# A change to a kernel

A Trainium2 kernel in Tile for eight cores. Each change is traced through the code before it is run; then its result is given, and at the end why.

## The inputs

From the reference program:

~~~python
kernel_name = 'mk_early_fusion_d2_tok_img256_r4_f450c7'
~~~

The reference program's inputs, by name, type and shape, before any split over the cores:

~~~text
x: bfloat16 [8, 64, 128, 64]
txt: bfloat16 [8, 32, 64]
L0_tok_W: bfloat16 [64, 1152]
L0_attn_w_qkv: bfloat16 [64, 192]
L0_attn_b_qkv: bfloat16 [192]
L0_attn_w_out: bfloat16 [64, 64]
L0_attn_b_out: bfloat16 [64]
L0_ffn_gate_w: bfloat16 [64, 16]
L0_ffn_gate_b: bfloat16 [16]
L0_ffn_w1: bfloat16 [16, 64, 128]
L0_ffn_b1: bfloat16 [16, 128]
L0_ffn_w2: bfloat16 [16, 128, 64]
L0_ffn_b2: bfloat16 [16, 64]
L0_ffn_gamma: bfloat16 [64]
L0_ffn_beta: bfloat16 [64]
L1_attn_E: bfloat16 [64, 256]
L1_attn_Dx: bfloat16 [256, 64]
L1_attn_Dy: bfloat16 [256, 64]
L1_ffn_Wg: bfloat16 [8, 64]
L1_ffn_bg: bfloat16 [8]
L1_ffn_W1: bfloat16 [8, 256, 64]
L1_ffn_b1: bfloat16 [8, 256]
L1_ffn_W2: bfloat16 [8, 64, 256]
L1_ffn_b2: bfloat16 [8, 64]
~~~

## The kernel

This version passes the check below.

~~~python
import numpy as np
import ml_dtypes
from concourse import mybir
import concourse.bass as bass
F32 = mybir.dt.float32
BF16 = mybir.dt.bfloat16
ACT = mybir.ActivationFunctionType
ALU = mybir.AluOpType
EPS = 1e-5
T = 1056
NT = 9
SAFE = 87.5
def input_shard_spec():
    b8 = (("core_a", "core_b", "hbm"), None, None)
    return {"x": b8 + (None,), "txt": b8}
def kernel(tc, ins, outs):
    nc = tc.nc
    out = outs[0]
    bfnp = ml_dtypes.bfloat16
    t = np.arange(16)[None, :]
    f = np.arange(9)[:, None]
    dft = np.concatenate([np.cos(2 * np.pi * t * f / 16) / 4, -np.sin(2 * np.pi * t * f / 16) / 4], 0)
    hi = dft.astype(bfnp).astype(np.float32)
    lo = (dft - hi)
    dft2 = np.concatenate([hi, lo], 0)
    dft2 = dft2.reshape(36, 2, 2, 4).transpose(0, 2, 1, 3).reshape(36, 16).astype(bfnp)
    s_ = np.arange(128)[:, None]
    tau = np.arange(256)[None, :]
    m0 = np.where(tau > s_, 0.97 ** (np.maximum(tau - 1 - s_, 0).astype(np.float64)), 0.0).astype(bfnp)
    c_dft = nc.inline_tensor(np.ascontiguousarray(dft2), name="c_dft")
    c_mask = nc.inline_tensor(np.ascontiguousarray(m0), name="c_mask")
    dct = np.broadcast_to(0.97 ** np.arange(256, dtype=np.float64), (128, 256)).astype(bfnp)
    dcs = (0.97 ** (255 - np.arange(256, dtype=np.float64))).reshape(2, 128).T.astype(np.float32)
    c_dct = nc.inline_tensor(np.ascontiguousarray(dct), name="c_dct")
    c_dcs = nc.inline_tensor(np.ascontiguousarray(dcs), name="c_dcs")
    c_idf = nc.inline_tensor(np.eye(128, dtype=np.float32), name="c_idf")
    c_idb = nc.inline_tensor(np.eye(128).astype(bfnp), name="c_idb")
    c_cen = nc.inline_tensor((np.eye(64) - 1.0 / 64).astype(bfnp), name="c_cen")
    from contextlib import ExitStack
    with ExitStack() as es:
        cp = es.enter_context(tc.tile_pool(name="const", bufs=1))
        wp = es.enter_context(tc.tile_pool(name="work", bufs=2))
        pp = es.enter_context(tc.tile_pool(name="pexp", bufs=3))
        ps = es.enter_context(tc.tile_pool(name="ps", bufs=2, space=bass.MemoryType.PSUM))
        dp = es.enter_context(tc.tile_pool(name="dram", bufs=1, space=bass.MemoryType.DRAM))
        def wk(shape, dt=F32):
            tag = "wk"
            if tail_mode[0]:
                wk_ctr[0] += 1
                tag = ("wk", "sc", "wk", "sc", "wk", "O")[wk_ctr[0] % 6]
            n = {"wk": 3, "sc": 2, "O": 1}[tag]
            p = ps.tile(shape, dt, tag=tag, name=tag, bufs=n)
            used = slots[tag]
            if cur[0] and len(used) >= n:
                cur[0].t = max(cur[0].t, touch.get(used[-n], 0.0) + LAT)
            used.append(p[:].tensor.name)
            return p
        tail_mode = [False]
        wk_ctr = [0]
        slots = {"wk": [], "sc": [], "O": []}
        touch = {}
        cur = [None]
        def scp(shape=(128, 2, 512), dt=F32):
            return ps.tile(list(shape), dt, tag="sc", name="sc", bufs=2)
        nc.scalar.preload_act_table_set("natural_log_exp_and_others")
        x = ins["x"]
        wl = cp.tile([36, 64, 64], BF16, name="wl")
        wsrc = ins["L0_tok_W"].rearrange("o (r c) -> r o c", c=64)
        nc.sync.dma_start(out=wl[0:18], in_=wsrc)
        nc.scalar.dma_start(out=wl[18:36], in_=wsrc)
        dftt = cp.tile([36, 16], BF16, name="dftt")
        nc.gpsimd.dma_start(out=dftt[:], in_=c_dft[:, :])
        X = cp.tile([128, 17, 4, 64], BF16, name="X")
        xs = x[0].rearrange("c (s tp j) v -> tp c s (j v)", tp=2, j=4)
        for q in range(2):
            for tp in range(2):
                eng = nc.sync if tp == 0 else nc.scalar
                eng.dma_start(out=X[tp * 64:(tp + 1) * 64, q * 8:(q + 1) * 8].rearrange("p s j v -> p s (j v)"), in_=xs[tp, :, q * 8:(q + 1) * 8])
        for tp in range(2):
            nc.gpsimd.dma_start(out=X[tp * 64:(tp + 1) * 64, 16], in_=x[0, :, 127:128, :].to_broadcast([64, 4, 64]))
        idf = cp.tile([128, 128], F32, name="idf")
        nc.gpsimd.dma_start(out=idf[:], in_=c_idf[:, :])
        idb = cp.tile([128, 128], BF16, name="idb")
        nc.sync.dma_start(out=idb[:], in_=c_idb[:, :])
        wqkv = cp.tile([65, 192], BF16, name="wqkv")
        nc.sync.dma_start(out=wqkv[0:64], in_=ins["L0_attn_w_qkv"][:, :])
        nc.sync.dma_start(out=wqkv[64:65], in_=ins["L0_attn_b_qkv"][None, :])
        txb = cp.tile([32, 64], BF16, name="txb")
        nc.sync.dma_start(out=txb[:], in_=ins["txt"][0])
        wo = cp.tile([65, 64], BF16, name="wo")
        nc.sync.dma_start(out=wo[0:64], in_=ins["L0_attn_w_out"][:, :])
        nc.sync.dma_start(out=wo[64:65], in_=ins["L0_attn_b_out"][None, :])
        gw0 = cp.tile([65, 16], BF16, name="gw0")
        nc.sync.dma_start(out=gw0[0:64], in_=ins["L0_ffn_gate_w"][:, :])
        nc.sync.dma_start(out=gw0[64:65], in_=ins["L0_ffn_gate_b"][None, :])
        w1a = cp.tile([128, 16, 128], BF16, name="w1a")
        nc.vector.memset(w1a[64:128], 0.0)
        nc.gpsimd.dma_start(out=w1a[0:64], in_=ins["L0_ffn_w1"].rearrange("e h f -> h e f"))
        nc.gpsimd.dma_start(out=w1a[64:65], in_=ins["L0_ffn_b1"][None, :, :])
        w2a = cp.tile([128, 16, 64], BF16, name="w2a")
        nc.gpsimd.dma_start(out=w2a[:], in_=ins["L0_ffn_w2"].rearrange("e f h -> f e h"))
        b2a = cp.tile([16, 64], BF16, name="b2a")
        nc.sync.dma_start(out=b2a[:], in_=ins["L0_ffn_b2"][:, :])
        gb = cp.tile([128, 2, 64], BF16, name="gb")
        nc.sync.dma_start(out=gb[:, 0], in_=ins["L0_ffn_gamma"][:].partition_broadcast(128))
        nc.sync.dma_start(out=gb[:, 1], in_=ins["L0_ffn_beta"][:].partition_broadcast(128))
        Er = cp.tile([64, 256], BF16, name="Er")
        nc.sync.dma_start(out=Er[:], in_=ins["L1_attn_E"][:, :])
        cen = cp.tile([64, 64], BF16, name="cen")
        nc.sync.dma_start(out=cen[:], in_=c_cen[:, :])
        Dr = cp.tile([128, 4, 64], BF16, name="Dr")
        nc.gpsimd.dma_start(out=Dr[:, 0:2], in_=ins["L1_attn_Dx"].rearrange("(k p) d -> p k d", p=128))
        nc.gpsimd.dma_start(out=Dr[:, 2:4], in_=ins["L1_attn_Dy"].rearrange("(k p) d -> p k d", p=128))
        mask = cp.tile([128, 256], BF16, name="mask")
        nc.sync.dma_start(out=mask[:], in_=c_mask[:, :])
        dct = cp.tile([128, 256], BF16, name="dct")
        nc.sync.dma_start(out=dct[:], in_=c_dct[:, :])
        dcs = cp.tile([128, 2], F32, name="dcs")
        nc.sync.dma_start(out=dcs[:], in_=c_dcs[:, :])
        wgr = cp.tile([8, 64], BF16, name="wgr")
        nc.sync.dma_start(out=wgr[:], in_=ins["L1_ffn_Wg"][:, :])
        gw1 = cp.tile([65, 8], BF16, name="gw1")
        nc.sync.dma_start(out=gw1[64:65], in_=ins["L1_ffn_bg"][None, :])
        W1r = cp.tile([128, 16, 64], BF16, name="W1r")
        nc.gpsimd.dma_start(out=W1r[:], in_=ins["L1_ffn_W1"].rearrange("e (k p) d -> p (e k) d", p=128))
        W2r = cp.tile([64, 8, 256], BF16, name="W2r")
        nc.gpsimd.dma_start(out=W2r[:], in_=ins["L1_ffn_W2"].rearrange("e d h -> d e h"))
        w1b = cp.tile([128, 16, 128], BF16, name="w1b")
        nc.vector.memset(w1b[64:128], 0.0)
        nc.sync.dma_start(out=w1b[64:65], in_=ins["L1_ffn_b1"].rearrange("e (k p) -> (e k) p", p=128)[None, :, :])
        b2b = cp.tile([8, 64], BF16, name="b2b")
        nc.sync.dma_start(out=b2b[:], in_=ins["L1_ffn_b2"][:, :])
        epst = cp.tile([128, 4], F32, name="epst")
        nc.vector.memset(epst[:, 0:1], EPS)
        nc.vector.memset(epst[:, 1:2], EPS * EPS)
        onesb = cp.tile([128, 128], BF16, name="onesb")
        nc.vector.memset(onesb[:], 1.0)
        o64 = cp.tile([64, 1], BF16, name="o64")
        nc.vector.memset(o64[:], 1.0 / 64)
        epsr = cp.tile([128, 256], F32, name="epsr")
        nc.gpsimd.memset(epsr[:], 1e-12)
        x1T = cp.tile([104, T], BF16, name="x1T")
        nc.vector.memset(x1T[64:104], 0.0)
        nc.vector.memset(x1T[64:65], 1.0)
        qM = [cp.tile([128, 2, 4, 256], BF16, name="qM%d" % i) for i in range(2)]
        for i in range(2):
            nc.vector.memset(qM[i][:], 0.0)
        negh = cp.tile([128, NT], F32, name="negh")
        nc.vector.memset(negh[:], -0.5)
        ring = [cp.tile([128, 256], BF16, name="ring%d" % i) for i in range(6)]
        for r_ in ring:
            nc.gpsimd.memset(r_[64:128], 0.0)
            nc.gpsimd.memset(r_[64:65], 1.0)
        rings = list(ring)
        pw = wk([128, 64, 8])
        for o in range(64):
            for tp in range(2):
                nc.tensor.matmul(pw[tp * 64:(tp + 1) * 64, o, :], lhsT=wl[:, o, :], rhs=dftt[:, tp * 8:(tp + 1) * 8], start=True, stop=True, skip_group_check=True)
        weff = cp.tile([128, 8, 64], BF16, name="weff")
        pwv = pw[:].rearrange("p o k -> p k o")
        nc.vector.tensor_copy(weff[:, 0:4], pwv[:, 0:4])
        nc.scalar.copy(weff[:, 4:8], pwv[:, 4:8])
        h = cp.tile([128, NT, 64], F32, name="h")
        emb = cp.tile([128, 32, 16], F32, name="emb")
        for vh in range(2):
            pe = wk([128, 16, 16])
            for k in range(8):
                s, jj = k // 4, k % 4
                for g in range(2):
                    v0 = g * 32 + vh * 16
                    nc.tensor.matmul(pe[g * 64:(g + 1) * 64], lhsT=weff[:, k, :], rhs=X[:, s:s + 16, jj, v0:v0 + 16], start=(k == 0), stop=(k == 7), skip_group_check=True)
            (nc.scalar.copy if vh else nc.vector.tensor_copy)(emb[:, vh * 16:(vh + 1) * 16].rearrange("p v n -> p n v"), pe[:])
        pes = [scp([128, 4, 64]) for g in range(2)]
        for g in range(2):
            for r in range(4):
                nc.tensor.transpose(pes[g][:, r], emb[g * 64:(g + 1) * 64, r * 8:(r + 1) * 8, :].rearrange("p v n -> p (v n)"), idf[g * 64:(g + 1) * 64, g * 64:(g + 1) * 64])
        nc.vector.memset(h[:, 8], 0.0)
        nc.vector.tensor_copy(h[0:32, 8], txb[:])
        wqp = cp.tile([104, 2, 2, 4, 32], BF16, name="wqp")
        nc.vector.memset(wqp[:], 0.0)
        nc.vector.memset(wqp[64:65, 1, :, :, 8:9], 1.0)
        nc.vector.tensor_copy(wqp[96:104, 0, :, :, 8], idb[96:104, 96:104].rearrange("p (h g) -> p h g", h=2))
        for a in range(2):
            nc.vector.tensor_copy(wqp[0:65, a, :, :, 0:8], wqkv[:, a * 64:(a + 1) * 64].rearrange("p (h g d) -> p h g d", h=2, g=4))
        vA = cp.tile([128, 8, 8, 9], BF16, name="vA")
        nc.gpsimd.memset(vA[:], 1.0)
        vX = cp.tile([128, 2, 4, 9], BF16, name="vX")
        nc.gpsimd.memset(vX[:], 0.0)
        kX = cp.tile([128, 2, 128], BF16, name="kX")
        nc.gpsimd.memset(kX[:], 0.0)
        for g in range(4):
            nc.gpsimd.memset(vX[32 * g:32 * g + 32, :, g, 8:9], 1.0)
        wsq = cp.tile([65, 128], BF16, name="wsq")
        nc.vector.tensor_tensor(wsq[:], wqkv[:, 0:128], wqkv[:, 0:128], ALU.mult)
        pb = wk([1, 128])
        nc.tensor.matmul(pb[:], lhsT=onesb[0:65, 0:1], rhs=wsq[:], start=True, stop=True)
        fb = cp.tile([1, 18], F32, name="fb")
        nc.vector.tensor_reduce(out=fb[:, 0:16], in_=pb[:].rearrange("p (h d) -> p h d", d=8), axis=mybir.AxisListType.X, op=ALU.add)
        nc.vector.tensor_tensor(fb[:, 0:8], fb[:, 0:8], fb[:, 8:16], ALU.mult)
        nc.vector.tensor_reduce(out=fb[:, 16:17], in_=fb[:, 0:8], axis=mybir.AxisListType.X, op=ALU.max)
        flag = cp.tile([1, 1], mybir.dt.int32, name="flag")
        nc.vector.tensor_scalar(flag[:], fb[:, 16:17], SAFE, None, ALU.is_gt)
        fv = nc.values_load(flag[0:1, 0:1], engines=(mybir.EngineType.PE, mybir.EngineType.DVE), min_val=0, max_val=1)
        def rsq(dst, src, bias):
            P = src.shape[0]
            nc.scalar.activation(dst, src, ACT.Ln, bias=bias[0:P])
            nc.scalar.activation(dst, dst, ACT.Exp, scale=-0.5)
        def rsq_pool(dst, src, eps):
            P, n = src.shape[0], src.shape[1]
            nc.gpsimd.tensor_scalar(dst, src, eps, 1.0, ALU.add, ALU.mult)
            nc.gpsimd.tensor_tensor(dst, dst, negh[0:P, 0:n], ALU.pow)
        def stats(src, P, nt, nm):
            st = wp.tile([128, NT, 6], F32, name="st" + nm)
            mv = wp.tile([128, NT, 2], F32, name="mv" + nm, bufs=4)
            for i in range(nt):
                nc.vector.bn_stats(st[0:P, i], src[0:P, i])
                nc.vector.bn_aggr(mv[0:P, i], st[0:P, i])
            return mv
        def ln(src, P, nt, nm, act=False, dt=BF16):
            mv = stats(src, P, nt, nm)
            r = wp.tile([128, NT], F32, name="r" + nm, bufs=4)
            if act:
                rsq(r[0:P, 0:nt], mv[0:P, 0:nt, 1], epst[:, 0:1])
            else:
                rsq_pool(r[0:P, 0:nt], mv[0:P, 0:nt, 1], EPS)
            o = wp.tile([128, NT, 64], dt, name="ln" + nm)
            for i in range(nt):
                (nc.vector if act or i == 0 else nc.gpsimd).tensor_scalar(o[0:P, i], src[0:P, i], mv[0:P, i, 0:1], r[0:P, i:i + 1], ALU.subtract, ALU.mult)
            return o, mv, r
        def to_T(src, P, nt, dst, D=64, eng=None):
            for i0 in range(0, nt, 4):
                n = min(4, nt - i0)
                p = wk([128, 1024], BF16)
                for i in range(n):
                    nc.tensor.transpose(p[0:D, i * P:(i + 1) * P], src[0:P, i0 + i], idb[0:P, 0:P])
                (eng or nc.vector.tensor_copy)(dst[:, i0 * P:(i0 + n) * P], p[0:D, 0:n * P])
        x1 = cp.tile([128, NT, 64], BF16, name="x1")
        rr = {}
        for src, i0, n, P in ((h[:, 8:9], 8, 1, 32), (pes[0], 0, 4, 128), (pes[1], 4, 4, 128)):
            mv = stats(src, P, n, "1_%d" % i0)
            r = wp.tile([128, NT], F32, name="r1_%d" % i0)
            rsq(r[0:P, 0:n], mv[0:P, 0:n, 1], epst[:, 0:1])
            if i0 == 4:
                nm = wp.tile([128, NT], F32, name="nm_%d" % i0)
                nc.vector.scalar_tensor_tensor(nm[0:P, 0:n], mv[0:P, 0:n, 0], -1.0, r[0:P, 0:n], ALU.mult, ALU.mult)
                for i in range(n):
                    nc.scalar.activation(x1[0:P, i0 + i], src[0:P, i], ACT.Identity, bias=nm[0:P, i:i + 1], scale=r[0:P, i:i + 1])
            else:
                for i in range(n):
                    nc.vector.tensor_scalar(x1[0:P, i0 + i], src[0:P, i], mv[0:P, i, 0:1], r[0:P, i:i + 1], ALU.subtract, ALU.mult)
        nc.scalar.copy(h[:, 0:4], pes[0][:])
        nc.scalar.copy(h[:, 4:8], pes[1][:])
        def x1_T(i0, n, P):
            to_T(x1[:, i0:i0 + n], P, n, x1T[0:64, i0 * 128:i0 * 128 + n * P])
        qT = cp.tile([128, 2, T], BF16, name="qT")
        kT = cp.tile([128, 2, T], BF16, name="kT")
        def project(a, hf, c0, n, eng):
            p = wk([128, 512])
            nc.tensor.matmul(p[:, 0:n], lhsT=wqp[:, a, hf].rearrange("p g d -> p (g d)"), rhs=x1T[:, c0:c0 + n], start=True, stop=True)
            eng((qT, kT)[a][:, hf, c0:c0 + n], p[:, 0:n])
        with tc.If(fv > 0):
            for i0, n, P in ((8, 1, 32), (0, 4, 128), (4, 4, 128)):
                x1_T(i0, n, P)
            for a in range(2):
                for hf in range(2):
                    for c0, n in ((0, 512), (512, 512), (1024, 32)):
                        project(a, hf, c0, n, nc.vector.tensor_copy)
            for it in range(NT):
                P = min(128, T - it * 128)
                cs = slice(it * 128, it * 128 + P)
                M = wp.tile([128, 8], F32, name="Mx", bufs=1)
                for hf in range(2):
                    for g in range(4):
                        sl = slice(32 * g, 32 * g + 8)
                        p = scp((128, 1024))
                        p2 = wk([128, 32])
                        for ci in range(2):
                            nc.tensor.matmul(p[0:P, ci * 512:(ci + 1) * 512], lhsT=qT[sl, hf, cs], rhs=kT[sl, hf, ci * 512:(ci + 1) * 512], start=True, stop=True)
                        nc.tensor.matmul(p2[0:P], lhsT=qT[sl, hf, cs], rhs=kT[sl, hf, 1024:1056], start=True, stop=True)
                        m1 = wp.tile([128, 2], F32, name="m1")
                        nc.vector.tensor_reduce(out=m1[0:P, 0:1], in_=p[0:P], axis=mybir.AxisListType.X, op=ALU.max)
                        nc.vector.tensor_reduce(out=m1[0:P, 1:2], in_=p2[0:P], axis=mybir.AxisListType.X, op=ALU.max)
                        nc.vector.tensor_scalar(M[0:P, hf * 4 + g:hf * 4 + g + 1], m1[0:P, 0:1], m1[0:P, 1:2], -1.0, ALU.max, ALU.mult)
                p2 = wk([128, 128])
                nc.tensor.transpose(p2[0:8, 0:P], M[0:P], idf[0:P, 0:P])
                nc.vector.tensor_copy(x1T[96:104, cs], p2[0:8, 0:P])
        for i0, n, P in ((0, 4, 128), (4, 4, 128), (8, 1, 32)):
            x1_T(i0, n, P)
        AC, VC = nc.scalar.copy, nc.vector.tensor_copy
        project(1, 0, 0, 512, AC)
        p = wk([128, 2, 256])
        for hf in range(2):
            nc.tensor.matmul(p[:, hf], lhsT=wqp[:, 0, hf].rearrange("p g d -> p (g d)"), rhs=x1T[:, 0:256], start=True, stop=True, skip_group_check=True)
        nc.vector.tensor_copy(qT[:, :, 0:256], p[:])
        project(1, 0, 512, 512, AC)
        def vproj(half):
            p = wk([128, 4, 64])
            for i in range(4):
                m = half * 4 + i
                nc.tensor.matmul(p[:, i], lhsT=x1T[0:65, m * 128:(m + 1) * 128], rhs=wqkv[:, 128:192], start=True, stop=True, skip_group_check=True)
            nc.vector.tensor_copy(vA[:, half * 4:half * 4 + 4, :, 0:8].rearrange("p m h d -> p (m h) d"), p[:].rearrange("p m (h d) -> p (m h) d", d=8))
        def late_qkv():
            vproj(0)
            project(1, 1, 0, 512, VC)
            vproj(1)
            project(1, 1, 512, 512, VC)
            p = wk([128, 2, 2, 32])
            for a, dst in ((1, kT), (0, qT)):
                for hf in range(2):
                    nc.tensor.matmul(p[:, a, hf], lhsT=wqp[:, a, hf].rearrange("p g d -> p (g d)"), rhs=x1T[:, 1024:1056], start=True, stop=True, skip_group_check=True)
            nc.vector.tensor_copy(kT[:, :, 1024:1056], p[:, 1])
            nc.vector.tensor_copy(qT[:, :, 1024:1056], p[:, 0])
            for g in range(4):
                sl = slice(32 * g, 32 * g + 32)
                (nc.vector if g % 2 else nc.gpsimd).tensor_copy(kX[sl, :, 32 * g:32 * g + 32], kT[sl, :, 1024:1056])
            xrep = cp.tile([65, 4, 32], BF16, name="xrep")
            nc.gpsimd.tensor_copy(xrep[:], x1T[0:65, None, 1024:1056].to_broadcast([65, 4, 32]))
            p = wk([128, 64])
            nc.tensor.matmul(p[:], lhsT=xrep[:].rearrange("p a b -> p (a b)"), rhs=wqkv[:, 128:192], start=True, stop=True)
            for g in range(4):
                sl = slice(32 * g, 32 * g + 32)
                nc.vector.tensor_copy(vX[sl, :, g, 0:8], p[sl].rearrange("p (h g d) -> p h g d", h=2, g=4)[:, :, g])
        class Chain:
            def __init__(self, t, gen, prio):
                self.t, self.gen, self.prio, self.eng = t, gen, prio, None
        cur[0] = Chain(0.0, None, 0)
        chains = []
        clk = {"P": 0.0, "V": 0.0, "S": 0.0, "G": 0.0}
        COST = {"P": (0.022, 0.00046), "V": (0.07, 0.00104), "S": (0.07, 0.00083), "G": (0.13, 0.0014)}
        LAT = 0.25
        class Meter:
            def __init__(self, eng, key):
                self.eng, self.key = eng, key
            def __getattr__(self, name):
                fn, key = getattr(self.eng, name), self.key
                def run(*a, **k):
                    o = k["out"] if "out" in k else a[0]
                    c = cur[0]
                    t = max(c.t + (LAT if c.eng not in (None, key) else 0.0), clk[key])
                    c.t = clk[key] = t + cost(key, o)
                    c.eng = key
                    for ap in list(a) + list(k.values()):
                        if isinstance(ap, bass.AP):
                            touch[ap.tensor.name] = c.t
                    return fn(*a, **k)
                return run
        def cost(key, o):
            n = 1
            for d in o.shape[1:]:
                n *= d
            return COST[key][0] + COST[key][1] * n * (TAIL_P if key == "P" and tail_mode[0] else 1.0)
        VE, SE, GE, TE = Meter(nc.vector, "V"), Meter(nc.scalar, "S"), Meter(nc.gpsimd, "G"), Meter(nc.tensor, "P")
        from contextlib import contextmanager
        @contextmanager
        def side():
            c = cur[0]
            t, e = c.t, c.eng
            yield
            c.t, c.eng = t, e
        def spawn(gen, prio, dt=0.0):
            chains.append(Chain(cur[0].t + dt, gen, prio))
        def lighter(n):
            a = max(cur[0].t, clk["S"]) + COST["S"][0] + COST["S"][1] * n + (0.0 if tail_mode[0] else ACT_BIAS)
            v = max(cur[0].t, clk["V"]) + COST["V"][0] + COST["V"][1] * n
            return SE if a < v else VE
        ACT_BIAS = 0.5
        TAIL_P = 2.0
        def relu(dst, src, n):
            if lighter(n) is SE:
                SE.activation(dst, src, ACT.Relu)
            else:
                VE.tensor_scalar(dst, src, 0.0, None, ALU.max)
        def pcopy(dst, src, n=256):
            e = lighter(n)
            (e.copy if e is SE else e.tensor_copy)(dst, src)
        WAIT = "wait"
        DT = cp.tile([64, 4, 128], BF16, name="DT")
        ET = cp.tile([128, 2, 64], BF16, name="ET")
        w2b = cp.tile([128, 16, 64], BF16, name="w2b")
        def prep_weights():
            def wtr(dst, src, P, M, n):
                i = 0
                while i < n:
                    c = min(n - i, 1024 // P, 8)
                    p = wk([128, 1024], BF16)
                    for j in range(c):
                        TE.transpose(p[0:M, j * P:(j + 1) * P], src(i + j), idb[0:P, 0:P])
                    VE.tensor_copy(dst(i, c), p[0:M, 0:c * P])
                    i += c
                    yield
            for c0, n in ((256, 512), (768, 256)):
                for hf in range(2):
                    project(0, hf, c0, n, VE.tensor_copy)
                    yield
            cur[0].prio = 2
            yield from wtr(lambda i, c: DT[:, i:i + c].rearrange("p a b -> p (a b)"), lambda i: Dr[:, i], 128, 64, 4)
            p = wk([128, 2, 64])
            for i in range(2):
                TE.matmul(p[:, i], lhsT=Er[:, i * 128:(i + 1) * 128], rhs=cen[:], start=True, stop=True, skip_group_check=True)
            VE.tensor_copy(ET[:], p[:])
            yield
            yield from wtr(lambda i, c: gw1[0:64, :], lambda i: wgr[:], 8, 64, 1)
            yield from wtr(lambda i, c: w1b[0:64, i:i + c].rearrange("p a b -> p (a b)"), lambda i: W1r[:, i], 128, 64, 16)
            yield from wtr(lambda i, c: w2b[:, i:i + c].rearrange("p a b -> p (a b)"), lambda i: W2r[:, i // 2, (i % 2) * 128:(i % 2 + 1) * 128], 64, 128, 16)
        blocks = [(256 * b, 128, 2, 2 * b) for b in range(4)] + [(1024, 32, 1, 8)]
        TXT = 4
        ATT_ORDER = (0, 1, TXT, 2, 3)
        STEP_US = 1.1
        UNIT_US = 1.2
        B_ACT = ()
        TAIL_ACT = (0, 1, 2, 3)
        TAIL_F = 0.7
        class Att:
            pass
        allitems = [(hf, jt) for hf in range(2) for jt in range(8)]
        qctr = [0]
        def att_prep(bi):
            A = Att()
            A.bi = bi
            t0, P, nt, m0_ = blocks[bi]
            N = P * nt
            A.qm = qM[qctr[0] % 2]
            qctr[0] += 1
            for g in range(4):
                sl = slice(32 * g, 32 * g + 32)
                o, i = A.qm[sl, :, g, 0:N], qT[sl, :, t0:t0 + N]
                if qctr[0] == 1:
                    (VE.tensor_copy, VE.tensor_copy, VE.tensor_copy, GE.tensor_copy)[g](o, i)
                else:
                    GE.tensor_copy(o, i)
            per = 1024 // (4 * N)
            A.steps = [allitems[i0:i0 + per] for i0 in range(0, 16, per)] + [None]
            A.scs = {}
            A.pe = {}
            A.O = None
            return A
        def att_scores(A, st):
            t0, P, nt, m0_ = blocks[A.bi]
            N = P * nt
            sc = scp((128, 1024))
            A.scs[st] = sc
            if True:
                if A.steps[st] is None:
                    for hf in range(2):
                        TE.matmul(sc[:, hf * 512:hf * 512 + N], lhsT=kX[:, hf, :], rhs=qT[:, hf, t0:t0 + N], start=True, stop=True, skip_group_check=True)
                    return
                for ii, (hf, jt) in enumerate(A.steps[st]):
                    gs = 2 if N == 256 else 4
                    for g in range(0, 4, gs):
                        c0 = (ii * 4 + g) * N
                        TE.matmul(sc[:, c0:c0 + gs * N], lhsT=kT[:, hf, jt * 128:(jt + 1) * 128], rhs=A.qm[:, hf, g:g + gs, 0:N], start=True, stop=True, skip_group_check=True)
        def att_exp(A, st):
            t0, P, nt, m0_ = blocks[A.bi]
            N = P * nt
            sc = A.scs.pop(st)
            pe_ = pp.tile([128, 1024], BF16, name="pe_")
            A.pe[st] = pe_
            if A.steps[st] is None:
                pv = pe_[:].rearrange("p (a b) -> p a b", a=2)[:, :, 0:N]
                SE.activation(pv, sc[:].rearrange("p (a b) -> p a b", a=2)[:, :, 0:N], ACT.Exp, scale=0.125)
            else:
                SE.activation(pe_[:], sc[:], ACT.Exp, scale=0.125)
        def att_av(A, st):
            t0, P, nt, m0_ = blocks[A.bi]
            N = P * nt
            if A.O is None:
                A.O = ps.tile([128, nt, 8, 9], F32, tag="O", name="O", bufs=1)
                A.first = True
            def av(o, l, r):
                TE.matmul(o, lhsT=l, rhs=r, start=A.first, stop=False, skip_group_check=True)
                A.first = False
            pe_ = A.pe.pop(st)
            if A.steps[st] is None:
                pv = pe_[:].rearrange("p (a b) -> p a b", a=2)[:, :, 0:N]
                for hf in range(2):
                    for it in range(nt):
                        av(A.O[0:P, it, hf * 4:hf * 4 + 4, :], pv[:, hf, it * P:(it + 1) * P], vX[:, hf])
            else:
                for ii, (hf, jt) in enumerate(A.steps[st]):
                    for g in range(4):
                        for it in range(nt):
                            c0 = (ii * 4 + g) * N + it * P
                            av(A.O[0:P, it, hf * 4 + g, :], pe_[:, c0:c0 + P], vA[:, jt, hf * 4 + g, :])
        def att_norm(A):
            t0, P, nt, m0_ = blocks[A.bi]
            rec = wp.tile([128, nt * 8], F32, name="rec")
            Of = A.O[:].rearrange("p n h d -> p (n h) d")
            VE.reciprocal(rec[0:P], Of[0:P, :, 8])
            A.ao = wp.tile([128, nt, 64], BF16, name="ao", bufs=4)
            VE.tensor_tensor(A.ao[0:P].rearrange("p n (h d) -> p (n h) d", d=8), Of[0:P, :, 0:8], rec[0:P, :, None].to_broadcast([P, nt * 8, 8]), ALU.mult)
        def att_proj(A):
            t0, P, nt, m0_ = blocks[A.bi]
            N = P * nt
            while not rings:
                yield WAIT
            aoT = rings.pop(0)
            sc = wk([128, 512])
            pT = sc[:, 0:256].bitcast(BF16)
            p = sc[:, 256:256 + nt * 64].rearrange("p (n d) -> p n d", d=64)
            for i in range(nt):
                TE.transpose(pT[0:64, i * P:(i + 1) * P], A.ao[0:P, i], idb[0:P, 0:P])
            VE.tensor_copy(aoT[0:64, 0:N], pT[0:64, 0:N])
            yield
            for it in range(nt):
                TE.matmul(p[0:P, it], lhsT=aoT[0:65, it * P:(it + 1) * P], rhs=wo[:], start=True, stop=True, skip_group_check=True)
            rings.append(aoT)
            hb = h[0:P, m0_:m0_ + nt]
            VE.tensor_tensor(hb, hb, p[0:P], ALU.add)
        scr_ctr = [0]
        def tposes(src, P, nt, D=64):
            p = wk([128, 1024], BF16)
            for i in range(nt):
                TE.transpose(p[0:D, i * P:(i + 1) * P], src[0:P, i], idb[0:P, 0:P])
            return p[0:D, 0:nt * P]
        def gate(xT, P, nt, gw, E, nm, tail, res):
            N = P * nt
            p = wk([128, nt, E])
            for it in range(nt):
                TE.matmul(p[0:P, it], lhsT=xT[0:65, it * P:(it + 1) * P], rhs=gw[:], start=True, stop=True, skip_group_check=True)
            lg = wp.tile([128, nt, E], F32, name="lg" + nm, bufs=4)
            VE.tensor_copy(lg[0:P], p[0:P])
            mx = wp.tile([128, nt, 8], F32, name="mx" + nm, bufs=4)
            for it in range(nt):
                VE.max(mx[0:P, it], lg[0:P, it])
            d = wp.tile([128, nt, E], F32, name="d" + nm, bufs=4)
            VE.tensor_tensor(d[0:P], lg[0:P], mx[0:P, :, 0:1].to_broadcast([P, nt, E]), ALU.subtract)
            yield
            SE.activation(d[0:P], d[0:P], ACT.Exp)
            c = wp.tile([128, nt, E], BF16, name="c" + nm, bufs=4)
            for it in range(nt):
                VE.scalar_tensor_tensor(c[0:P, it], lg[0:P, it], mx[0:P, it, 1:2], d[0:P, it], ALU.is_ge, ALU.mult)
            rs = wp.tile([128, nt], F32, name="rs" + nm, bufs=4)
            VE.tensor_reduce(out=rs[0:P], in_=c[0:P], axis=mybir.AxisListType.X, op=ALU.add)
            VE.reciprocal(rs[0:P], rs[0:P])
            res.append((c, rs, cur[0].t))
        ffns = [0]
        FFN_MAX = 3
        def cur_prio():
            return cur[0].prio
        def ffn(xT, P, nt, gw, w1, w2, b2, kpe, nm, tail):
            N = P * nt
            E = 16 // kpe
            while ffns[0] >= FFN_MAX:
                yield WAIT
            ffns[0] += 1
            res = []
            spawn(gate(xT, P, nt, gw, E, nm, tail, res), cur_prio() - 0.5)
            hs = wp.tile([128, 16, N], BF16, name="hs%d" % N, bufs=3)
            last = cur[0].t
            for i0 in range(0, 16, 2):
                p = wk([128, 2, 256])
                for j in range(2):
                    TE.matmul(p[:, j, 0:N], lhsT=w1[:, i0 + j], rhs=xT[:, 0:N], start=True, stop=True, skip_group_check=True)
                with side():
                    relu(hs[:, i0:i0 + 2], p[:, :, 0:N], 2 * N)
                    last = cur[0].t
                yield
            while not res:
                yield WAIT
            rings.append(xT)
            c, rs, tg = res[0]
            with side():
                cur[0].t = max(cur[0].t, tg)
                cT = wp.tile([E, N], BF16, name="cT%s%d" % (nm, N), bufs=3)
                pcopy(cT[:], tposes(c, P, nt, E))
            cur[0].t = max(cur[0].t, last + LAT)
            yield
            prs = []
            for it in range(nt):
                for e0 in range(0, E, 8):
                    yp = wk([128, 8, 64])
                    for e in range(8):
                        for kk in range(kpe):
                            i = (e0 + e) * kpe + kk
                            TE.matmul(yp[0:P, e], lhsT=hs[:, i, it * P:(it + 1) * P], rhs=w2[:, i], start=(kk == 0), stop=(kk == kpe - 1), skip_group_check=True)
                    pr = wp.tile([128, 8, 64], BF16, name="pr", bufs=8)
                    with side():
                        VE.tensor_tensor(pr[0:P], yp[0:P], c[0:P, it, e0:e0 + 8, None].to_broadcast([P, 8, 64]), ALU.mult)
                        last = cur[0].t
                    prs.append((it, pr))
                    yield
            cur[0].t = max(cur[0].t, last + LAT)
            yield
            ffns[0] -= 1
            A = wk([128, nt, 64])
            for it in range(nt):
                TE.matmul(A[0:P, it], lhsT=cT[:, it * P:(it + 1) * P], rhs=b2[:], start=(it == 0), stop=False, skip_group_check=True)
            for ii, (it, pr) in enumerate(prs):
                for e in range(8):
                    TE.matmul(A[0:P, it], lhsT=idb[0:P, 0:P], rhs=pr[0:P, e], start=False, stop=(ii == len(prs) - 1 and e == 7), skip_group_check=True)
            return A, rs
        def ln_steps(src, P, nt, nm, tail, dt=BF16):
            mv = stats(src, P, nt, nm)
            r = wp.tile([128, NT], F32, name="r" + nm, bufs=4)
            if tail_mode[0]:
                yield
                rsq(r[0:P, 0:nt], mv[0:P, 0:nt, 1], epst[:, 0:1])
                yield
            else:
                rsq_pool(r[0:P, 0:nt], mv[0:P, 0:nt, 1], EPS)
                yield
            o = wp.tile([128, nt, 64], dt, name="ln" + nm, bufs=4)
            for i in range(nt):
                VE.tensor_scalar(o[0:P, i], src[0:P, i], mv[0:P, i, 0:1], r[0:P, i:i + 1], ALU.subtract, ALU.mult)
            return o, mv, r
        def stage_ffn0(bi, tail):
            t0, P, nt, m0_ = blocks[bi]
            N = P * nt
            hb = h[:, m0_:m0_ + nt]
            x2, _, _ = yield from ln_steps(hb, P, nt, "2", tail)
            with side():
                GE.tensor_tensor(hb[0:P], hb[0:P], gb[0:P, 1:2].to_broadcast([P, nt, 64]), ALU.add)
            while not rings:
                yield WAIT
            x2T = rings.pop(0)
            pcopy(x2T[0:64, 0:N], tposes(x2, P, nt))
            yield
            A, rs = yield from ffn(x2T, P, nt, gw0, w1a, w2a, b2a, 1, "a", tail)
            y = wp.tile([128, nt, 64], F32, name="y", bufs=4)
            for it in range(nt):
                VE.scalar_tensor_tensor(y[0:P, it], A[0:P, it], rs[0:P, it:it + 1], x2[0:P, it], ALU.mult, ALU.add)
            yield
            yn, _, _ = yield from ln_steps(y, P, nt, "y", tail, dt=F32)
            VE.tensor_tensor(yn[0:P, 0:nt], yn[0:P, 0:nt], gb[0:P, 0:1].to_broadcast([P, nt, 64]), ALU.mult)
            VE.tensor_tensor(hb[0:P], hb[0:P], yn[0:P, 0:nt], ALU.add)
            yield
        xT = cp.tile([128, 2, T], BF16, name="xT")
        R = cp.tile([128, T + 1], F32, name="R")
        VE.memset(R[:, 0:1], 0.0)
        Sf = cp.tile([128, 2, 64], F32, name="Sf")
        l1_scan = [0]
        l1_state = [0]
        def stage_l1(bi, tail):
            t0, P, nt, m0_ = blocks[bi]
            N = P * nt
            hb = h[:, m0_:m0_ + nt]
            while l1_state[0] < bi - 1:
                yield WAIT
            v, mv, r = yield from ln_steps(hb, P, nt, "v", tail)
            vT = wp.tile([64, 256], BF16, name="vT", bufs=4)
            pcopy(vT[:, 0:N], tposes(v, P, nt))
            with side():
                r2 = wp.tile([128, NT], F32, name="rr2", bufs=4)
                GE.tensor_tensor(r2[0:P, 0:nt], r[0:P, 0:nt], r[0:P, 0:nt], ALU.mult)
                GE.tensor_tensor(r2[0:P, 0:nt], r2[0:P, 0:nt], mv[0:P, 0:nt, 1], ALU.mult)
                rsq_pool(r2[0:P, 0:nt], r2[0:P, 0:nt], EPS)
                lnv = wp.tile([128, nt, 64], BF16, name="lvv", bufs=4)
                lnd = wp.tile([128, nt, 64], BF16, name="lnd", bufs=4)
                for it in range(nt):
                    GE.tensor_scalar(lnv[0:P, it], v[0:P, it], r2[0:P, it:it + 1], 1.0, ALU.mult, ALU.mult)
                    if bi != TXT:
                        GE.tensor_scalar(lnd[0:P, it], v[0:P, it], r2[0:P, it:it + 1], dcs[0:P, it:it + 1], ALU.mult, ALU.mult)
            yield
            pu = wk([128, 2, 256])
            for k in range(2):
                TE.matmul(pu[:, k, 0:N], lhsT=DT[:, k], rhs=vT[:, 0:N], start=True, stop=True, skip_group_check=True)
            yield
            u = wp.tile([128, 2, 256], BF16, name="u", bufs=3)
            relu(u[:, :, 0:N], pu[:, :, 0:N], 2 * N)
            yield
            while l1_scan[0] != bi:
                yield WAIT
            pU = wk([128, 256])
            for k in range(2):
                TE.matmul(pU[:, 0:N], lhsT=onesb[:], rhs=u[:, k, 0:N], start=(k == 0), stop=(k == 1))
            VE.tensor_tensor_scan(R[:, t0 + 1:t0 + 1 + N], pU[:, 0:N], epsr[:, 0:N], R[:, t0:t0 + 1], ALU.max, ALU.min)
            d = wp.tile([128, 256], F32, name="dd")
            VE.scalar_tensor_tensor(d[:, 0:N], R[:, t0:t0 + N], 0.97e12, pU[:, 0:N], ALU.mult, ALU.add)
            VE.tensor_scalar(d[:, 0:N], d[:, 0:N], 1e-12, None, ALU.max)
            yield
            SE.activation(d[:, 0:N], d[:, 0:N], ACT.Ln)
            bb = wp.tile([128, 256], F32, name="bb")
            SE.activation(bb[:, 0:N], d[:, 0:N], ACT.Exp, scale=-1.0)
            yield
            a = wp.tile([128, 256], F32, name="aa")
            with side():
                GE.tensor_scalar(a[:, 0:N], bb[:, 0:N], 0.97, 1.0, ALU.mult, ALU.mult)
            bu = wp.tile([128, 2, 256], F32, name="bu")
            VE.tensor_tensor(bu[:, :, 0:N], u[:, :, 0:N], bb[:, None, 0:N].to_broadcast([128, 2, N]), ALU.mult)
            for k in range(2):
                init = 0.0 if t0 == 0 else xT[:, k, t0 - 1:t0]
                VE.tensor_tensor_scan(xT[:, k, t0:t0 + N], a[:, 0:N], bu[:, k, 0:N], init, ALU.mult, ALU.add)
            l1_scan[0] += 1
            xd = wp.tile([128, 2, 256], BF16, name="xd")
            with side():
              if bi:
                GE.tensor_tensor(xd[:, :, 0:N], xT[:, :, t0:t0 + N], dct[:, None, 0:N].to_broadcast([128, 2, N]), ALU.mult)
            yield
            Pms = []
            for s in range(nt):
                off = s * 128
                Gs = wk([128, 256])
                for k in range(2):
                    TE.matmul(Gs[0:P, off:N], lhsT=xT[:, k, t0 + off:t0 + off + P], rhs=xT[:, k, t0 + off:t0 + N], start=(k == 0), stop=(k == 1))
                Pm = wp.tile([128, 256], BF16, name="Pm%d" % s, bufs=3)
                VE.tensor_tensor(Pm[0:P, off:N], Gs[0:P, off:N], mask[0:P, 0:N - off], ALU.mult)
                Pms.append(Pm)
            while l1_state[0] != bi:
                yield WAIT
            if bi:
                Sb = wp.tile([128, 2, 64], BF16, name="Sb")
                with side():
                    GE.tensor_copy(Sb[:], Sf[:])
            yield
            As = wk([64, 256])
            if bi:
                for k in range(2):
                    TE.matmul(As[:, 0:N], lhsT=Sb[:, k], rhs=xd[:, k, 0:N], start=(k == 0), stop=False, skip_group_check=True)
            for s in range(nt):
                off = s * 128
                TE.matmul(As[:, off:N], lhsT=lnv[0:P, s], rhs=Pms[s][0:P, off:N], start=(s == 0 and bi == 0), stop=(s == nt - 1), skip_group_check=True)
            aT = wp.tile([64, 256], BF16, name="aT", bufs=4)
            pcopy(aT[:, 0:N], As[:, 0:N])
            yield
            sq = wp.tile([64, 256], BF16, name="sq", bufs=4)
            with side():
              GE.tensor_tensor(sq[:, 0:N], aT[:, 0:N], aT[:, 0:N], ALU.mult)
            py = wk([128, 2, 256])
            for k in range(2):
                TE.matmul(py[:, k, 0:N], lhsT=DT[:, 2 + k], rhs=aT[:, 0:N], start=True, stop=True, skip_group_check=True)
            yy = wp.tile([128, 2, 256], BF16, name="yy")
            VE.scalar_tensor_tensor(yy[:, :, 0:N], py[:, :, 0:N], 0.0, xT[:, :, t0:t0 + N], ALU.max, ALU.mult)
            if bi != TXT:
                xk = wk([128, nt, 2, 128], BF16)
                for it in range(nt):
                    for k in range(2):
                        TE.transpose(xk[:, it, k], xT[:, k, t0 + it * 128:t0 + (it + 1) * 128], idb[:])
                yield
                xs_ = wp.tile([128, nt, 2, 128], BF16, name="xs_")
                pcopy(xs_[:], xk[:], 512)
            yield
            pq = wk([128, nt, 66])
            for it in range(nt):
                TE.matmul(pq[0:P, it, 64:65], lhsT=sq[:, it * P:(it + 1) * P], rhs=o64[:], start=True, stop=True, skip_group_check=True)
                for k in range(2):
                    TE.matmul(pq[0:P, it, 0:64], lhsT=yy[:, k, it * P:(it + 1) * P], rhs=ET[:, k], start=(k == 0), stop=(k == 1), skip_group_check=True)
            mw = stats(pq[:, :, 0:64], P, nt, "w")
            rw = wp.tile([128, NT], F32, name="rw", bufs=4)
            VE.scalar_tensor_tensor(rw[0:P, 0:nt], pq[0:P, :, 64], EPS, mw[0:P, 0:nt, 1], ALU.mult, ALU.add)
            if bi != TXT:
                dS = wk([128, 2, 64])
                for k in range(2):
                    for it in range(nt):
                        TE.matmul(dS[:, k], lhsT=xs_[:, it, k], rhs=lnd[:, it], start=(it == 0), stop=(it == nt - 1), skip_group_check=True)
                if bi == 0:
                    VE.tensor_copy(Sf[:], dS[:])
                else:
                    VE.scalar_tensor_tensor(Sf[:], Sf[:], float(0.97 ** 256), dS[:], ALU.mult, ALU.add)
            l1_state[0] += 1
            if tail_mode[0]:
                yield
                rsq(rw[0:P, 0:nt], rw[0:P, 0:nt], epst[:, 1:2])
                yield
            else:
                rsq_pool(rw[0:P, 0:nt], rw[0:P, 0:nt], EPS * EPS)
                yield
            for it in range(nt):
                VE.scalar_tensor_tensor(hb[0:P, it], pq[0:P, it, 0:64], rw[0:P, it:it + 1], hb[0:P, it], ALU.mult, ALU.add)
            yield
        def stage_ffn1(bi, tail):
            t0, P, nt, m0_ = blocks[bi]
            N = P * nt
            hb = h[:, m0_:m0_ + nt]
            x3, _, _ = yield from ln_steps(hb, P, nt, "3", tail)
            while not rings:
                yield WAIT
            x3T = rings.pop(0)
            pcopy(x3T[0:64, 0:N], tposes(x3, P, nt))
            yield
            A, rs = yield from ffn(x3T, P, nt, gw1, w1b, w2b, b2b, 2, "b", tail)
            ob = cp.tile([P, nt, 64], BF16, name="ob%d" % m0_)
            for it in range(nt):
                VE.scalar_tensor_tensor(ob[:, it], A[0:P, it], rs[0:P, it:it + 1], hb[0:P, it], ALU.mult, ALU.add)
            yield
            ev = evs[bi]
            cc.remote_dma_broadcast_einops(ev[:], ob[:], remote_sem=cc.sems[bi], repeat="R p n d -> S p R n d")
            cc.wait_inc(cc.sems[bi], 16, acquire=[ev[:]])
            for it in range(nt):
                nc.sync.dma_start(out=out[:, t0 + it * P:t0 + (it + 1) * P, :].rearrange("r p d -> p r d"), in_=ev[:, :, it])
        def rest(A):
            bi = A.bi
            yield from att_proj(A)
            cur[0].prio = PRIO[bi]
            yield
            yield from stage_ffn0(bi, False)
            yield from stage_l1(bi, False)
            cur[0].prio = PRIO[bi] + 1.5
            yield from stage_ffn1(bi, False)
        PRIO = {0: 2, 1: 3, TXT: 6, 2: 4, 3: 5}
        evs = [cp.tile([b[1], 8, b[2], 64], BF16, name="ev%d" % i) for i, b in enumerate(blocks)]
        with tc.collective(replica_groups=[list(range(8))], shared_outs=[e[:] for e in evs], sems=5) as cc:
            def attn_seq():
                seq = []
                atts = {}
                for bi in ATT_ORDER:
                    seq += [(bi, st) for st in range(3 if bi == TXT else 17)]
                done, ex = {}, {}
                me = cur[0]
                def scores(i):
                    if i < len(seq):
                        bi, st = seq[i]
                        if bi not in atts:
                            atts[bi] = att_prep(bi)
                        att_scores(atts[bi], st)
                        done[i] = me.t
                def expo(i):
                    if i < len(seq):
                        bi, st = seq[i]
                        me.t = done[i]
                        att_exp(atts[bi], st)
                        ex[i] = me.t
                scores(0)
                scores(1)
                late_qkv()
                expo(0)
                yield
                for i, (bi, st) in enumerate(seq):
                    A = atts[bi]
                    expo(i + 1)
                    if st == 8 or (st == 1 and bi == TXT):
                        k = ATT_ORDER.index(bi) + 1
                        if k < len(ATT_ORDER):
                            with side():
                                atts[ATT_ORDER[k]] = att_prep(ATT_ORDER[k])
                    me.t = ex[i]
                    scores(i + 2)
                    me.t = ex[i]
                    att_av(A, st)
                    if st == len(A.steps) - 1:
                        att_norm(A)
                        if bi == ATT_ORDER[-1]:
                            tail_mode[0] = True
                        spawn(rest(A), 1)
                    me.t = ex.get(i + 1, me.t)
                    yield
            chains.append(Chain(3.0, prep_weights(), -1))
            chains.append(Chain(0.0, attn_seq(), 0))
            with tc.manual_schedule(engines={mybir.EngineType.PE, mybir.EngineType.Activation}):
                while chains:
                    now = max(min(c.t for c in chains), clk["P"])
                    c = min((c for c in chains if c.t <= now), key=lambda c: (c.prio, c.t))
                    cur[0] = c
                    v_ = next(c.gen, "end")
                    if v_ == "end":
                        chains.remove(c)
                    elif v_ == WAIT:
                        others = [o.t for o in chains if o is not c]
                        c.t = max(c.t, min(others)) + 0.1
                        c.eng = None
                print("CLK", clk)
~~~

## The check

Each version is built for the chip and then run in the instruction-level simulator with its race detector on. The run must end, and the outputs must be finite and agree with the reference within bounds. A version can fail by a data race, a semaphore race, a deadlock, NaN or inf, wrong values, a read of memory that it has not written, or a refusal by the build. The simulator fills memory that was never written with NaN and refuses most reads of bytes that still belong to an earlier tile. Tile gives a tile its slot at its first write; tiles of one tag take their slots in the order in which the code first writes them, while other ready work may be reordered; a deadlock over slots is found when the kernel is built.

## Change 1, to the kernel above

~~~diff
--- before.py
+++ after.py
@@ -53,6 +53,7 @@
             used = slots[tag]
             if cur[0] and len(used) >= n:
                 cur[0].t = max(cur[0].t, touch.get(used[-n], 0.0) + LAT)
+                cur[0].eng = None
             used.append(p[:].tensor.name)
             return p
         tail_mode = [False]
@@ -327,7 +328,7 @@
         chains = []
         clk = {"P": 0.0, "V": 0.0, "S": 0.0, "G": 0.0}
         COST = {"P": (0.022, 0.00046), "V": (0.07, 0.00104), "S": (0.07, 0.00083), "G": (0.13, 0.0014)}
-        LAT = 0.25
+        LAT = 0.2
         class Meter:
             def __init__(self, eng, key):
                 self.eng, self.key = eng, key
@@ -336,14 +337,30 @@
                 def run(*a, **k):
                     o = k["out"] if "out" in k else a[0]
                     c = cur[0]
-                    t = max(c.t + (LAT if c.eng not in (None, key) else 0.0), clk[key])
-                    c.t = clk[key] = t + cost(key, o)
+                    t = c.t + (LAT if c.eng not in (None, key) else 0.0)
+                    c.t = book(key, t, cost(key, o))
                     c.eng = key
                     for ap in list(a) + list(k.values()):
                         if isinstance(ap, bass.AP):
                             touch[ap.tensor.name] = c.t
                     return fn(*a, **k)
                 return run
+        busy = {"V": [], "G": []}
+        def book(key, t, d):
+            if key not in busy:
+                clk[key] = max(t, clk[key]) + d
+                return clk[key]
+            iv = busy[key]
+            i = len(iv)
+            while i and iv[i - 1][1] > t:
+                i -= 1
+            while i < len(iv) and iv[i][0] < t + d:
+                t = max(t, iv[i][1])
+                i += 1
+            iv.insert(i, (t, t + d))
+            del iv[:-60]
+            clk[key] = max(clk[key], t + d)
+            return t + d
         def cost(key, o):
             n = 1
             for d in o.shape[1:]:
@@ -364,7 +381,7 @@
             v = max(cur[0].t, clk["V"]) + COST["V"][0] + COST["V"][1] * n
             return SE if a < v else VE
         ACT_BIAS = 0.5
-        TAIL_P = 2.0
+        TAIL_P = 1.7
         def relu(dst, src, n):
             if lighter(n) is SE:
                 SE.activation(dst, src, ACT.Relu)
@@ -374,6 +391,13 @@
             e = lighter(n)
             (e.copy if e is SE else e.tensor_copy)(dst, src)
         WAIT = "wait"
+        def ready(c):
+            if c.prio <= 0:
+                return c.t
+            tag = ("wk", "sc", "wk", "sc", "wk", "O")[(wk_ctr[0] + 1) % 6] if tail_mode[0] else "wk"
+            n = {"wk": 3, "sc": 2, "O": 1}[tag]
+            used = slots[tag]
+            return max(c.t, touch.get(used[-n], 0.0) + LAT) if len(used) >= n else c.t
         DT = cp.tile([64, 4, 128], BF16, name="DT")
         ET = cp.tile([128, 2, 64], BF16, name="ET")
         w2b = cp.tile([128, 16, 64], BF16, name="w2b")
@@ -654,7 +678,6 @@
             pu = wk([128, 2, 256])
             for k in range(2):
                 TE.matmul(pu[:, k, 0:N], lhsT=DT[:, k], rhs=vT[:, 0:N], start=True, stop=True, skip_group_check=True)
-            yield
             u = wp.tile([128, 2, 256], BF16, name="u", bufs=3)
             relu(u[:, :, 0:N], pu[:, :, 0:N], 2 * N)
             yield
@@ -725,7 +748,6 @@
                 for it in range(nt):
                     for k in range(2):
                         TE.transpose(xk[:, it, k], xT[:, k, t0 + it * 128:t0 + (it + 1) * 128], idb[:])
-                yield
                 xs_ = wp.tile([128, nt, 2, 128], BF16, name="xs_")
                 pcopy(xs_[:], xk[:], 512)
             yield
@@ -837,8 +859,8 @@
             chains.append(Chain(0.0, attn_seq(), 0))
             with tc.manual_schedule(engines={mybir.EngineType.PE, mybir.EngineType.Activation}):
                 while chains:
-                    now = max(min(c.t for c in chains), clk["P"])
-                    c = min((c for c in chains if c.t <= now), key=lambda c: (c.prio, c.t))
+                    now = max(min(ready(c) for c in chains), clk["P"])
+                    c = min((c for c in chains if ready(c) <= now), key=lambda c: (c.prio > 0, c.t))
                     cur[0] = c
                     v_ = next(c.gen, "end")
                     if v_ == "end":
~~~

### Trace

1. Hunks in order.
- `wk`: after the modelled slot wait, `cur[0].eng = None`. Tags wk (3 slots), sc (2), O (1).
- `LAT` goes from 0.25 to 0.2.
- `Meter.run` calls a new `book`, which keeps interval lists for V and G.
- `TAIL_P` goes from 2.0 to 1.7.
- New `ready(c)` reads `wk_ctr`, `slots` and `touch`.
- `stage_l1`: the `yield` between the `pu` matmuls and `relu` is gone.
- `stage_l1`: the `yield` between the `xk` transposes and their copy is gone.
- Main loop: eligibility is `ready(c) <= now`, and the key is `(c.prio > 0, c.t)` in place of `(c.prio, c.t)`.

2. The first question is whether any hunk adds an instruction or operand. None does. The timing model affects `lighter(n)`, which picks SE or VE for `relu` and `pcopy`. Both engines were already possible for every call: they read PSUM and write bf16 to SBUF. Operands stay legal and no tile grows, so there is no space change. What really changes is the order in which the chains emit.

3. New names. `book` uses `clk` and `busy`, `busy` being defined before the first Meter call. `ready` uses `wk_ctr`, `slots`, `touch`, `tail_mode` and `LAT`, all in enclosing scope when the loop runs. `len(used) >= n` guards `used[-n]`. In `book`, the backward walk stops at the first interval ending at or before t, and the forward walk pushes t past overlaps. `del iv[:-60]` only forgets old bookings. All of this is build-time arithmetic, so it closes.

4. Does emission order still put writers before readers? Queries for blocks 1 to 3 come from `prep_weights` (`project(0, hf, 256, 512)` and so on), and `att_prep(1)` is called at step 8 of block 0. The prep chain starts at 3.0 with prio -1; attention starts at 0.0 with prio 0. Both now sort as False, hence by `c.t`. The project matmuls use `nc.tensor`, which is not metered; their VE copies cost about 0.6, 0.6, 0.34 and 0.34, so they finish near 5 if the V list is free. An attention unit costs about 0.92 on S (`0.07 + 1024*0.00083`) and the first `Exp` ends near 4.6, so step 8 falls near 12. The four projections are emitted first, with a margin of about 7.

5. After that prep has prio 2 and writes `DT`, `ET`, `gw1`, `w1b` and `w2b`. P use per attention unit is about 0.72 of 0.92, so a prep step of about 0.65 fits roughly every third unit, and prep may reach into block 1's attention. Block 0's chain must pass `att_proj` and a whole `ffn` before reading `DT`. Prep carries the older `c.t`, and the new key favours it over block 0's chain, where the old key only tied at 2. Unwritten weights are therefore not indicated.

6. Order between blocks. `while l1_scan[0] != bi` protects `R` and `xT`; `while l1_state[0] != bi` protects `Sf`. These are generator conditions, independent of the key. `while l1_state[0] < bi - 1` holds at most two l1 stages in flight, which matches the two slots of `dd`, `bb`, `aa`, `bu`, `xd` and `yy`. Values do not depend on the new order.

7. Can the loop spin for ever? A WAIT sets `c.t = max(c.t, min(others)) + 0.1`, so the waiter passes the lowest other chain. All prio > 0 chains share the same slot floor in `ready`, and `now` is at least the minimum of `ready`, so a candidate always exists. Rings number 6 for five blocks; `ffns` is released by a holder that waits only on its gate. It ends.

8. Slot deadlock: a PSUM tile held over a `yield` whose later accessor is on PE or ACT, whose order is fixed. `pu` and `xk` no longer span a yield, which removes two such cases. `Gs`, `As`, `py`, `yp`, the gate's `p` and the ffn's `A` are read in the step that writes them. Two remain: `sc` in `att_proj` (transposes, copy, `yield`, then matmuls into the same tile) and `pq`.

9. `att_proj`: while `sc` is held over the yield, other wk tiles share the two slots left; if those stay held too and neither comes free first, the next one needs the slot of `sc`, whose release needs a later PE matmul. Formerly prio 1 favoured its return; now only `c.t` does. With transposes ending at Te, the copy ends near Te + 0.2 + 0.07 + 0.27 = Te + 0.54 on a free V. An ffn chain restores `c.t` to its PE time through `side()`: two steps of two 256-column outputs (0.28 each) bring it to Te + 0.56, just past 0.54. Then `att_proj` has the lower `c.t` and returns before the third tile. The margin is thin. A `V` interval already booked would push the copy later and could let a third allocation pass.

10. What moderates this: each allocation also takes `touch.get(used[-n]) + LAT`, so an ffn chain is paced by its consumers (about 0.5 to 0.6 each), and attention work taken first on P advances time. The yp steps of ffn0 cost about 0.41 on P, and the `w1b` prep steps carry their 1.1 VE copy in `c.t`, so they come back late. For the third allocation `used[-3]` is `sc`, giving a floor of its touch plus 0.2, with the tie again broken by `c.t`. Nothing printed forbids the bad order outright, and nothing forces it.

11. `pq` outside the tail: its later reader is VE, fed by `rsq_pool` on GpSimd. No later PE or ACT instruction is needed, so a waiting PE matmul is released. In the tail `rsq` runs on ACT after a yield, but the six-entry tag rotation comes back to the one-slot tag O only after six allocations, wk and sc have other slots, and `dS` accounts for one. Five more inside about one VE latency is unlikely at tail PE costs.

12. `pr` has 8 slots, held until the final `A` matmuls. An ffn0 of two tiles holds 4, an ffn1 of two holds 2, and TXT holds 2 or 1. `FFN_MAX = 3` would allow 4+4+2 = 10, but blocks are about 17 units apart. The close pair is block 1 and TXT: 4 + 2, plus 2 from block 0's ffn1, makes 8 and fits. In the tail, block 3 with a late block 2 could come near, though block 2 should by then be past ffn0. `hs256` has 3 slots for three ffns.

13. PSUM groups: `start` flags are untouched. Separate live tiles hold separate banks, and Tile orders engines per bank. The Trainium skill states that `first_mm` clears bits over the whole bank on the written quadrants; within a tile the order stays as emitted by one chain, so interleaving adds no second open group to a bank.

14. Weighing: race, wrong values, unwritten reads and refusal have no support. Deadlock over `sc` in `att_proj`, then `pr`, is possible on an unfavourable modelled order but not certain. The riskiest access is the post-yield matmul into `p`; the modelled `c.t` after `VE.tensor_copy(aoT...)` narrowly brings it back before a third allocation. The forecast is a pass, with a real remainder for deadlock.

Verdict before the run: it passes the check (chance of passing: 60 in 100).

### Result

The version deadlocked.

~~~text
concourse.bass_interp.DeadlockException: Deadlock detected!
Tile ln2_2600 (needed by I-2601, InstTensorScalarPtr from kernel.py::346) is waiting for a slot of tag 'ln2' (without tag= or offset=, a tile's tag is its name) of pool 'work' (bufs=4); all of that tag's slots are held by ln2_1680, ln2_2450, ln2_2465, ln2_2523.
If the tiles on a line above must be live at the same time, raise bufs= for their tag or give some of them another tag.
Core 0, ins I-2603, InstTensorTensor from kernel.py::346 deadlocked waiting for instruction I-2601, InstTensorScalarPtr from kernel.py::346 to complete in instruction I-2603
Core 0, ins I-2603, InstTensorTensor from kernel.py::346 deadlocked waiting for instruction I-2602, InstTensorScalarPtr from kernel.py::346 to complete in instruction I-2603
Core 0, ins I-2611, InstActivation from kernel.py::346 deadloc
~~~

## Trying a fix

The message names `ln2_2600`, waiting for tag `ln2` (4 slots) held by `ln2_1680`, `ln2_2450`, `ln2_2465`, `ln2_2523`; its last line is cut. `stage_ffn0` makes one `ln2` per block and holds it through `ffn` until `y`, so all five blocks overlap. `LAT = 0.2` brings this about: attention occupies PE until 0.2 + 0.515 + 0.209 = 0.924 after `ex[i]`, while `ex[i+1]` comes 0.920 after it, so attention stays eligible and delays the other chains. The key `(c.prio > 0, c.t)` then lets lagging blocks catch up before block 0 emits its `A` matmuls, likely behind the last block's transposes on fixed PE order. A repair by capacity must supply five slots. The same lockstep admits three two-tile ffn0 calls, 12 `pr` tiles against 8 slots. Capacity retains the change's ordering and timing model.

~~~diff
--- before.py
+++ after.py
@@ -598,5 +598,5 @@
                             i = (e0 + e) * kpe + kk
                             TE.matmul(yp[0:P, e], lhsT=hs[:, i, it * P:(it + 1) * P], rhs=w2[:, i], start=(kk == 0), stop=(kk == kpe - 1), skip_group_check=True)
-                    pr = wp.tile([128, 8, 64], BF16, name="pr", bufs=8)
+                    pr = wp.tile([128, 8, 64], BF16, name="pr", bufs=12)
                     with side():
                         VE.tensor_tensor(pr[0:P], yp[0:P], c[0:P, it, e0:e0 + 8, None].to_broadcast([P, 8, 64]), ALU.mult)
@@ -624,5 +624,5 @@
                 rsq_pool(r[0:P, 0:nt], mv[0:P, 0:nt, 1], EPS)
                 yield
-            o = wp.tile([128, nt, 64], dt, name="ln" + nm, bufs=4)
+            o = wp.tile([128, nt, 64], dt, name="ln" + nm, bufs=5)
             for i in range(nt):
                 VE.tensor_scalar(o[0:P, i], src[0:P, i], mv[0:P, i, 0:1], r[0:P, i:i + 1], ALU.subtract, ALU.mult)
~~~

Five `ln2` slots cover every block, and 12 `pr` slots cover `FFN_MAX = 3` calls of four tiles, so neither tag can block the fixed PE order. The additions cost about 5 KiB per partition, well inside SBUF by count. The modelled emission order is unchanged, so no new interleaving arises. The remaining risk is a PSUM slot hidden behind this fault: `sc` in `att_proj` or `pq` in the tail. A pass is expected. Chance of passing: 72 in 100.

The patched version passed the check.

The run confirms that the slots suffice for the emitted order, with key and timing model kept. It does not test `LAT = 0.2` as the trigger, and the try's sum does not single that value out: at 0.25 the same sum is 0.974, which also exceeds 0.920. What differs is when the `Exp` after `ex[i+1]` may start: its scores allow it at 0.715 + 0.2 = 0.915, before 0.920, where 0.25 gives 0.765 + 0.25 = 1.015. The run also does not test the `pr` hunk alone, or the PE order that the try guessed with "likely"; nothing ran on a chip. The patch cures the fault, giving up only SBUF space. Moving the `FFN_MAX` wait together with `ffns[0] += 1` before `ln_steps` in `stage_ffn0` would instead cap live `x2` tiles at three; moving the wait alone would not, since several chains could pass it before any is counted. That form was not run.

## Why change 1 failed

The rule comes from the code: a tile's slot returns only after its last access, and PE and ACT keep the emitted order. `x2` is written before `while ffns[0] >= FFN_MAX`, so that cap never limited it. If the PE transposes of a fifth `x2` are emitted before the final `A` matmuls of all four holders, PE waits for a tile whose slot can be freed only after some of those matmuls; the printed part of the message names the slots but not this PE link. Before the change `(c.prio, c.t)` with `PRIO` ranked earlier full blocks first inside `stage_ffn0`, which let their `x2` tiles end sooner; `(c.prio > 0, c.t)` removed that ranking.

On a chip. The build stops while the instructions are being ordered, so no program exists and nothing reaches a chip.

The trace in hindsight. Step 12 went wrong. It counted `pr` and `hs` but never `o = wp.tile([128, nt, 64], dt, name="ln" + nm, bufs=4)`, and it assumed that blocks "about 17 units apart" stay apart, with block 2 "by then" past `ffn0`. That spacing is attention's; completion depends on the key, which no longer ranks blocks. Asking which work tile lives across all of `ffn` finds `x2`.

Step 12's "4+4+2 = 10" is also not the largest sum, since three two-tile `ffn0` can be in flight together.

Step 8 framed slot deadlock as a matter of PSUM tiles, and of the SBUF work tags only those of steps 6 and 12 were counted. Its "Two remain" also leaves out attention's own `sc` and `O` tiles, which cross yields; they do no harm, since among the chains only attention uses those tags until the tail. Step 5 did see that the new key goes by `c.t`, but used it only for weight order; the old key's tie at 2 was broken by `c.t` as well, so the contrast it drew there was no change.

The fault that step 14 ranked first, the `att_proj` tile over its `yield`, is not in the message as printed. The patched version keeps those lines and the new key, and it passed.

To carry over. When a change alters the key by which hand-scheduled chains are chosen, count every tile that lives across yields, SBUF work tags included, against its `bufs`, with all chains in flight; a cap such as `FFN_MAX` protects only tiles first written after it.
